# A change to a kernel

A Trainium2 kernel in raw Bass. Each change is traced through the code before it is run; then its result is given, and at the end why.

## The inputs

From the reference program:

~~~python
kernel_name = 'mk_xattn_ffn_d2_seqx_r8_2e4a65'
~~~

The reference program's inputs, by name, type and shape:

~~~text
x: float32 [16, 128, 128]
ctx_768: float32 [16, 128, 96]
L0_xattn_wq: float32 [128, 128]
L0_xattn_bq: float32 [128]
L0_xattn_wk: float32 [96, 128]
L0_xattn_bk: float32 [128]
L0_xattn_wv: float32 [96, 128]
L0_xattn_bv: float32 [128]
L0_xattn_wo: float32 [128, 128]
L0_xattn_bo: float32 [128]
L0_ffn_gate_w: float32 [8, 128]
L0_ffn_We: float32 [8, 128, 128]
L1_xattn_Wq: float32 [128, 1024]
L1_xattn_Wk: float32 [96, 1024]
L1_xattn_Wv: float32 [96, 1024]
L1_xattn_Wo: float32 [1024, 128]
L1_xattn_bo: float32 [128]
L1_xattn_q_down: float32 [128, 32]
L1_xattn_q_up: float32 [32, 1024]
L1_xattn_q_alpha: float32 [1]
L1_xattn_k_down: float32 [96, 32]
L1_xattn_k_up: float32 [32, 1024]
L1_xattn_k_alpha: float32 [1]
L1_xattn_v_down: float32 [96, 32]
L1_xattn_v_up: float32 [32, 1024]
L1_xattn_v_alpha: float32 [1]
L1_xattn_o_down: float32 [1024, 32]
L1_xattn_o_up: float32 [32, 128]
L1_xattn_o_alpha: float32 [1]
L1_xattn_Wk_ipa: float32 [96, 1024]
L1_xattn_Wv_ipa: float32 [96, 1024]
L1_ffn_router_w1: float32 [128, 128]
L1_ffn_router_w2: float32 [128, 16]
L1_ffn_w1: float32 [16, 128, 256]
L1_ffn_w2: float32 [16, 128, 256]
L1_ffn_w3: float32 [16, 256, 128]
~~~

## The kernel

This version passes the check below. Parts that the changes do not touch are left out, as marked.

~~~python
from contextlib import ExitStack
import concourse.bass as bass
from concourse import mybir
F32 = mybir.dt.float32
BF16 = mybir.dt.bfloat16
I32 = mybir.dt.int32
ALU = mybir.AluOpType
ACT = mybir.ActivationFunctionType
X = mybir.AxisListType.X
B, S, D = 16, 128, 128
C = 96
H = 16
D0 = D // H
D1 = 64
ID = H * D1
RANK = 32
IPA = 4
# ... lines 18 to 23 left out
CH = 4
NCH = H // CH
BANK = 512
def named(make, prefix, names):
    return type(prefix, (), {name: make(f"{prefix}_{name}") for name in names.split()})
def after(eng, sem, value):
    if not isinstance(value, int) or value >= 1:
        eng.wait_ge(sem, value)
def there(b):
    return not isinstance(b, int) or 0 <= b < B
def there_expert(e):
    return not isinstance(e, int) or e < E1
def pipelined(eng, body, before_last=None):
    for b in (-1, 0, 1):
        body(b, b % 2)
    with eng.Fori(0, (B - 4) // 4) as i:
        for k in range(4):
            body(i * 4 + (k + 2), k % 2)
    for b in (B - 2, B - 1, B):
        if b == B - 1 and before_last:
            before_last()
        body(b, b % 2)
def build_program(nc, T, out):
    with ExitStack() as ctx:
        def sb(name, shape, dt=F32):
# ... lines 49 to 60 stand in the diff
        ident_bf = sb("ident_bf", [128, 128], BF16)
        pick = sb("pick", [H, H, 128], BF16)
        minus_half = sb("minus_half", [128, B])
        x_all = sb("x_all", [128, B, D])
        ctx_all = sb("ctx_all", [128, B, C])
        stats = sb("stats", [128, B, 6])
        mv = sb("mv", [128, B, 2])
        veps = sb("veps", [128, B])
        rstd = sb("rstd", [128, B, 1])
# ... lines 70 to 89 left out
        early = Arena("early", 15872)
        late = Arena("late", 11776)
        wide = Arena("wide", 8192)
        ctx_in = sb("ctx_in", [128, 2, 128])
        xn = sb("xn", [128, 2, D])
        xT = sb("xT", [128, 2, 128])
        cT = sb("cT", [128, 2, 128])
        qT = sb("qT", [128, 2, 128])
        q_bf = sb("q_bf", [128, 2, 128], BF16)
# ... lines 99 to 111 stand in the diff
        pT = sb("pT", [128, 2, CH, 128])
        rsum = sb("rsum", [128, 2, H])
        o = wide.take([128, 2, ID])
        oT = wide.take([128, 2, 8, 128])
        attn1_slots = late.at
        wq0 = early.take([D, D])
        wk0 = early.take([C, D])
# ... lines 119 to 126 stand in the diff
        lower = sb("lower", [128, E0, E0])
        ys = early.take([128, 2, E0, D])
        ysum = sb("ysum", [128, 2, D])
        attn0_end, early.at = early.at, 0
        xn0 = early.take([128, B, D])
        xT0 = early.take([128, B, 128])
        lg = early.take([128, B, E0])
        beat = early.take([128, B, E0, E0])
        tie = early.take([128, B, E0, E0])
        nbeat = early.take([128, B, E0])
        top0 = early.take([128, B])
        ew = early.take([128, B, E0])
# ... lines 139 to 143 left out
        early.at = attn0_end
# ... lines 145 to 155 left out
        ipa_pT = sb("ipa_pT", [H * IPA + 1, 2, 128])
# ... lines 157 to 160 left out
        ext = late.take([C + RANK, 2, C])
# ... lines 162 to 187 left out
        xT4, hT4 = (kT[:, n, :, :].rearrange("p (n k) t -> p n k t", n=4) for n in range(2))
        oh = kT
# ... lines 190 to 193 left out
        ex_sum = sb("ex_sum", [128, 2, 1])
        top = sb("top", [128, 2, CAP])
        top_at = sb("top_at", [128, 2, CAP], mybir.dt.uint32)
        top_at_f = sb("top_at_f", [128, 2, CAP])
        slot_at = sb("slot_at", [128, B, EG])
# ... lines 199 to 210 stand in the diff
                            "smax maxed negT negT_sb score exp pv rsum o oTr0 oTr1 oT_sb proj x_new stats "
                            "ipa_score ipa_step ipa_sub ipa_exp ipa_p ipa_turn ipa_pT")
        R = named(sem, "r", "wide count xn tr xT hid h logit step ex turned slot")
        G = named(sem, "g", "xn row turned oh got xg")
        X1 = named(sem, "x", "w0 w1 w2 w3 gv silu h eo eo_act eo_dve")
        w_in = (X1.w0, X1.w1, X1.w2, X1.w3)
        Y = named(sem, "y", "sum x_new stored")
        turn_bank = [bank[n] for n in (0, 3, 4, 7)]
        def down_rows(n):
            return slice(0, RANK) if n == 0 else slice(C, C + RANK)
# ... lines 221 to 223 left out
        def engines_meet(eng, n):
            eng.drain().then_inc(phase_end, 1)
            eng.wait_ge(phase_end, 5 * n)
        def act_exp(act, Z, keys, width, b, j):
            act.wait_ge(Z.score, b * NCH + j + 1)
            after(act, Z.pv, b * NCH + j - 1)
            act.activation(pT[0:keys, j % 2, :, :], blocks(SCB[j % 2], keys), ACT.Exp,
                           scale=float(width) ** -0.5).then_inc(Z.exp, 1)
        def dve_max(dve, Z, f, j, column, keys):
            dve.wait_ge(Z.smax, f * NCH + j + 1)
            after(dve, Z.negT, f)
            dve.tensor_reduce(negmax[:, column:column + CH], blocks(MAXB)[:, :, 0:keys], X, ALU.max,
                              negate=True).then_inc(Z.maxed, 1)
        def dve_negmaxT(dve, Z, f, uf, to):
            dve.wait_ge(Z.negT, f + 1)
            dve.tensor_copy(negmaxT[0:H, uf, :], to[0:H, 0:128]).then_inc(Z.negT_sb, 1)
        def dve_xn(dve, Z, b, u):
            dve.tensor_scalar(xn[:, u, :], x_all[:, b, :], mv[:, b, 0:1], rstd[:, b, :],
                              ALU.subtract, ALU.mult).then_inc(Z.xn, 1)
        def dve_residual(dve, Z, t, add):
            dve.tensor_tensor(x_all[:, t, :], add, x_all[:, t, :], ALU.add).then_inc(Z.x_new, 1)
# ... lines 245 to 264 stand in the diff
        def experts(eng, first, body):
            first(0, 0, 0)
            with eng.Fori(0, EG - 1) as i:
                for q in range(4):
# ... lines 269 to 273 left out
        def eo_got(q, half, n):
            return bank[4 + 2 * (q % 2) + half][32 * n:32 * n + 32, 0:2 * D].rearrange("p (k d) -> p k d", k=2)
        def eo_rows(g, q, half, n):
            return eo_all[32 * q:32 * q + 32, :, :, :].rearrange("p (h k n) g d -> p h n g k d", h=2, k=2)[:, half, n, g, :, :]
        @block.sync
        def _(sp):
            def load(first, end, x_done, ctx_done):
# ... lines 281 to 296 stand in the diff
                sp.dma_start(w[0:rows, :], T["L1_xattn_" + name]).then_inc(got.attn1, 16)
            sp.dma_start(wo1[:, :, :], T["L1_xattn_Wo"].rearrange("(c p) n -> p c n", p=128)).then_inc(got.attn1, 16)
            sp.dma_start(ipa_v[H * IPA:H * IPA + 1, :, :], T["L1_xattn_bo"].rearrange("(a b n) -> a b n", a=1, b=1)
                         .broadcast_to((1, B, D))).then_inc(got.attn1, 16)
            for n, name in enumerate("qkvo"):
                sp.dma_start(alpha[:, n:n + 1], T[f"L1_xattn_{name}_alpha"].rearrange("(a n) -> a n", a=1)
                             .broadcast_to((128, 1))).then_inc(got.attn1, 16)
            for n, (name, rows) in enumerate((("q", D), ("k", C), ("v", C))):
                sp.dma_start(down[0:rows, n, :], T[f"L1_xattn_{name}_down"]).then_inc(got.attn1, 16)
                sp.dma_start((up_q[:, :], wk1[C:C + RANK, :], wv1[C:C + RANK, :])[n], T[f"L1_xattn_{name}_up"])\
                    .then_inc(got.attn1, 16)
            sp.dma_start(down_o[:, :, :], T["L1_xattn_o_down"].rearrange("(c p) r -> p c r", p=128)).then_inc(got.attn1, 16)
            sp.dma_start(up_o[:, :], T["L1_xattn_o_up"]).then_inc(got.attn1, 16)
            sp.dma_start(ctx_ipa[:, :], T["ctx_768"][:, ORG:S, :].rearrange("b j c -> b j c")).then_inc(got.attn1, 16)
            sp.dma_start(wki[:, :], T["L1_xattn_Wk_ipa"]).then_inc(got.attn1, 16)
            sp.dma_start(wvi[:, :], T["L1_xattn_Wv_ipa"]).then_inc(got.attn1, 16)
# ... lines 313 to 341 left out
        def _(pool):
            pool.memset(minus_half[:, :], -0.5).then_inc(made.consts, 1)
            pool.memset(ident[:, :], 0.0).then_inc(made.ident, 1)
            pool.memset(ident_bf[:, :], 0.0).then_inc(made.ident, 1)
            pool.wait_ge(made.ident, 2)
            for m in (ident, ident_bf):
                pool.affine_select(out=m[:, :], in_=m[:, :], compare_op=ALU.not_equal, fill=1.0, base=0,
                                   pattern=[[-1, 128]], channel_multiplier=1).then_inc(made.ident, 1)
            pool.memset(hmask[:, :], 1.0).then_inc(made.hmask, 1)
            for base, way in ((0, 1), (D0 - 1, -1)):
                pool.wait_ge(made.hmask, 1 if way == 1 else 2)
                pool.affine_select(out=hmask[:, :], in_=hmask[:, :], compare_op=ALU.is_ge, fill=0.0, base=base,
                                   pattern=[[-D0 * way, H]], channel_multiplier=way).then_inc(made.hmask, 1)
            pool.memset(negmax[:, :], 0.0).then_inc(made.consts, 1)
            pool.tensor_copy(ext[:, :, :], ident[:, 0:C].unsqueeze(1).broadcast_to((128, 2, C))).then_inc(made.ext, 1)
            def rstds(n, first, end):
                pool.wait_ge(ln.veps, 2 * n - 1 if first == 0 else 2 * n)
# ... lines 359 to 388 stand in the diff
            pool.memset(ipa_kT, 0.0).then_inc(W.zeros, 1)
            pool.memset(ipa_vT, 0.0).then_inc(W.zeros, 1)
            pool.memset(lower[:, :, :], 1.0).then_inc(F.lower, 1)
            pool.wait_ge(F.lower, 1)
# ... lines 393 to 395 left out
            pool.memset(mT[C:128, :, :], 0.0).then_inc(made.pad, 1)
            pool.wait_ge(made.pad, 2)
            pool.wait_ge(W.made, 19)
            pool.memset(v1[:, :, :, D1:D1 + 1], 1.0)
            rstds(3, 0, B - 2)
            rstds(3, B - 2, B)
            engines_meet(pool, 2)
            def body(b, u):
                f, uf = b + 1, 1 - u
                if isinstance(b, int) and b == -1:
                    pool_ctx(pool, Z, 0, 0)
                    pool_ctx(pool, Z, 1, 1)
                if there(b + 2) and not (isinstance(b, int) and b == -1):
                    pool_ctx(pool, Z, b + 2, u)
# ... lines 410 to 416 left out
            pool.tensor_copy(rw2_wide[:, :].rearrange("p (b n) -> p b n", b=8)[:, :, 0:E1],
                             rw2[:, :].unsqueeze(1).broadcast_to((D, 8, E1))).then_inc(R.wide, 1)
            rstds(4, 0, B - 2)
            rstds(4, B - 2, B)
            engines_meet(pool, 3)
            def body(b, u):
                pool.wait_ge(R.tr, 4)
                after(pool, G.got, b - 1)
                pool.tensor_copy(xn[:, u, :], xn_all[:, b, :]).then_inc(G.xn, 1)
            body(0, 0)
            body(1, 1)
            with pool.Fori(0, B // 2 - 1) as i:
                body(i * 2 + 2, 0)
                body(i * 2 + 3, 1)
            engines_meet(pool, 4)
# ... lines 432 to 439 stand in the diff
                    dve.bn_aggr(mv[:, b, :], stats[:, b, :]).then_inc(ln.mv, 1)
                dve.wait_ge(ln.mv, (n - 1) * B + end)
                dve.tensor_scalar(veps[:, first:end], mv[:, first:end, 1], EPS, None, ALU.add).then_inc(ln.veps, 1)
            def first_statistics(first, end, loaded):
                dve.wait_ge(loaded, 16)
# ... lines 445 to 505 stand in the diff
            dve.tensor_copy(gateT[:, :], TB[:, 0:E0]).then_inc(F.gateT, 1)
            dve.wait_ge(F.lower, 2)
            normalize(xn0, B - 2, B, 4, F.xn)
            steps = 0
            def step(ins):
                nonlocal steps
                steps += 1
                ins.then_inc(F.step, 1)
# ... lines 514 to 516 left out
            step(dve.tensor_copy(lg[:, :, :], PB[0][:, 0:B * E0].rearrange("p (b e) -> p b e", b=B)))
# ... lines 518 to 532 left out
            def body(b, u):
                t, half = b - 1, E0 // 2
# ... lines 535 to 562 left out
            def norm(b, u, j):
                dve.wait_ge(Z.pv, b * NCH + j + 1)
                got_o = OB[j % 2][:, 0:CH * (D1 + 1)].rearrange("p (h d) -> p h d", h=CH)
                sums = rsum[:, u, CH * j:CH * j + CH]
                dve.reciprocal(sums, got_o[:, :, D1]).then_inc(Z.rsum, 1)
                dve.wait_ge(Z.rsum, b * NCH + j + 1)
                dve.tensor_tensor(o[:, u, CH * D1 * j:CH * D1 * (j + 1)].rearrange("p (h d) -> p h d", h=CH),
                                  got_o[:, :, 0:D1], sums.unsqueeze(2).broadcast_to((128, CH, D1)), ALU.mult)\
                    .then_inc(Z.o, 1)
# ... lines 572 to 687 left out
            def body(b, u):
                after(dve, G.turned, b - 1)
                for g in range(EG):
                    ins = dve.tensor_scalar(oh_bf[:, u, g, :], count[:, :], slot_at[:, b, g:g + 1], None, ALU.is_equal)
                ins.then_inc(G.row, 1)
# ... lines 693 to 703 left out
            def body(e, g, q):
                if there_expert(e + 1):
                    gated(e + 1, g, q + 1)
                for k in range(EG):
                    dve.tensor_scalar(ohw[:, e, k, :], count[:, :], slot_at[:, e, k:k + 1],
                                      slot_w[:, e, k:k + 1], ALU.is_equal, ALU.mult)
                dve.wait_ge(X1.eo, e + 1)
                for n in range(4):
                    ins = dve.tensor_copy(eo_rows(g, q, 1, n), eo_got(q, 1, n))
                ins.then_inc(X1.eo_dve, 1)
# ... lines 714 to 716 left out
            with dve.Fori(0, B // 2) as i:
                for u in range(2):
                    b = i * 2 + u
                    dve.wait_ge(Y.sum, b + 1)
                    dve.tensor_tensor(x_all[:, b, :], bank[u][:, 0:D], x_all[:, b, :], ALU.add).then_inc(Y.x_new, 1)
        @block.scalar
# ... lines 723 to 756 stand in the diff
                act.activation(xT0[:, 4 * n:4 * n + 4, :], blocks(turn_bank[n]), ACT.Copy).then_inc(F.xT, 1)
            act.wait_ge(F.step, 3)
            act.activation(ew[:, :, :], ew[:, :, :], ACT.Exp).then_inc(F.ex, 1)
            act.wait_ge(got.attn1, 16 * 20)
            act.activation(alpha[:, :], alpha[:, :], ACT.Copy, scale=1.0 / RANK).then_inc(W.alpha, 1)
            act.wait_ge(W.alpha, 1)
            act.wait_ge(W.turned, 3)
            act.wait_ge(made.ext, 1)
            for n, to in enumerate((downT[:, 0, :], ext[C:C + RANK, 0, :], ext[C:C + RANK, 1, :])):
                rows = down_rows(n)
                act.activation(to, blocks(PB[1])[rows, n, 0:(D, C, C)[n]], ACT.Copy, scale=alpha[rows, n:n + 1])\
                    .then_inc(W.downT, 1)
            for n in range(2):
                act.activation(downT[:, 1 + 4 * n:5 + 4 * n, :], blocks(SCB[n], RANK), ACT.Copy,
                               scale=alpha[0:RANK, 3:4]).then_inc(W.downT, 1)
# ... lines 772 to 808 left out
            for b in range(B):
                act.wait_ge(F.y, b + 1)
                after(act, F.ysum, b - 1)
                for e in range(E0 // 2):
                    act.activation(ys[:, b % 2, e, :], blocks((SCB, OB)[b % 2][0])[:, e, :], ACT.Copy,
                                   scale=ffn_w[:, b, e:e + 1]).then_inc(F.ys0, 1)
# ... lines 815 to 866 left out
            def body(b, u):
                t = b - 1
                if there(b):
                    act.wait_ge(G.turned, b + 1)
                    after(act, G.got, b - 1)
                    act.activation(oh[:, u, 0:4, 0:128], blocks(bank[u]), ACT.Copy).then_inc(G.oh, 1)
                if there(t):
                    act.wait_ge(G.got, t + 1)
                    act.activation(xgT[:, t, :, :], bank[2 + (1 - u)][:, :].rearrange("p (e s) -> p e s", e=E1), ACT.Copy)\
                        .then_inc(G.xg, 1)
# ... lines 877 to 884 left out
            def silus(e, g, q):
                for c in range(2):
                    act.wait_ge(X1.gv, 2 * e + c + 1)
                    after(act, X1.h, 2 * e + c - 1)
                    act.activation(sg[:, c, :], bank[2 * c][:, :], ACT.Silu).then_inc(X1.silu, 1)
            def body(e, g, q):
                if there_expert(e + 1):
                    silus(e + 1, g, q + 1)
                act.wait_ge(X1.eo, e + 1)
                for n in range(4):
                    ins = act.activation(eo_rows(g, q, 0, n), eo_got(q, 0, n), ACT.Copy)
                ins.then_inc(X1.eo_act, 1)
            act.drain().then_inc(X1.eo_act, 2)
            experts(act, silus, body)
            engines_meet(act, 5)
        @block.tensor
# ... lines 901 to 990 stand in the diff
            def logits(n):
                pe.wait_ge(F.xT, n + 1)
                for b in range(4 * n, 4 * n + 4):
                    mm = pe.matmul(PB[0][:, E0 * b:E0 * b + E0], xT0[:, b, :], gateT[:, :], start=True, stop=True)
                mm.then_inc(F.logit, 1)
            for n in range(4):
                pe.wait_ge(F.xn, 4 * n + 4)
# ... lines 998 to 1000 left out
                for k in range(4):
                    mm = pe.transpose(blocks(turn_bank[n])[:, k, :], xn0[:, 4 * n + k, :], ident[:, :])
                mm.then_inc(F.tr, 1)
# ... lines 1004 to 1014 left out
            def fold(s):
# ... lines 1016 to 1018 left out
                if s < 2:
                    for c in range(4):
                        part = slice(128 * (4 * s + c), 128 * (4 * s + c) + 128)
                        pe.matmul(blocks(to)[:, c, :], wq1[:, part], ident[:, :], start=True, stop=False)
                        mm = pe.matmul(blocks(to)[:, c, :], up_q[:, part], downT[:, 0, :], start=False, stop=True)
                elif s < 4:
                    for c in range(4):
                        part = slice(128 * (4 * (s - 2) + c), 128 * (4 * (s - 2) + c) + 128)
# ... lines 1027 to 1078 left out
            def maxima(f, uf, j):
                if j == 0:
                    pe.wait_ge(Z.x_bf, f + 1)
                pe.wait_ge(Z.k_bf, 2 * f + 1 + j // 2)
                after(pe, Z.maxed, f * NCH + j)
                pe.matmul(blocks(MAXB)[:, :, 0:ORG], x_bf[:, uf, :], k_bf[:, uf, CH * j:CH * j + CH, 0:ORG],
                          start=True, stop=True).then_inc(Z.smax, 1)
            def scores(b, u, j):
                if j == 0:
                    for s in (Z.negT_sb, Z.k0_sb, Z.k1_sb, Z.k2_sb, Z.k3_sb):
                        pe.wait_ge(s, b + 1)
                after(pe, Z.exp, b * NCH + j - 1)
                for g in range(CH):
                    h = CH * j + g
                    to = blocks(SCB[j % 2], ORG)[:, g, :]
                    pe.matmul(to, pick[0:H, h, 0:ORG], negmaxT[0:H, u, :], start=True, stop=False)
                    mm = pe.matmul(to, kT[:, u, h, 0:ORG], xT[:, u, :], start=False, stop=True)
                mm.then_inc(Z.score, 1)
            def values(b, u, j):
                pe.wait_ge(Z.exp, b * NCH + j + 1)
                if j == 0:
                    pe.wait_ge(Z.v0_sb, b + 1)
                    pe.wait_ge(Z.v1_sb, b + 1)
                after(pe, Z.o, b * NCH + j - 1)
                for g in range(CH):
                    mm = pe.matmul(OB[j % 2][:, (D1 + 1) * g:(D1 + 1) * (g + 1)], pT[0:ORG, j % 2, g, :],
                                   v1[0:ORG, u, CH * j + g, :], start=True, stop=True)
                mm.then_inc(Z.pv, 1)
# ... lines 1107 to 1273 left out
~~~

## The check

Each version is built for the chip and then run in the instruction-level simulator with its race detector on. The run must end, and the outputs must be finite and agree with the reference within bounds. A version can fail by a data race, a semaphore race, a deadlock, NaN or inf, wrong values, a read of memory that it has not written, or a refusal by the build. The simulator fills memory that was never written with NaN and refuses most reads of bytes that still belong to an earlier tile. The race detector takes semaphore waits and drains, with what follows from them, as order. Queue order serves between TensorE's matmuls and transposes, except in the row-tile case below; on another engine it does not order a compute instruction's write after an earlier compute instruction's read, whatever the distance. It also counts as data races, when nothing orders them, two engines on one PSUM bank and 32-partition quadrant, reads included; two matmuls from different row tiles of one tiling mode into one bank and quadrant; and two Pool instructions in which different Q7 cores both read or both write the same 16 partitions, the cores being counted from each operand's start partition. A wait on an engine's compute instruction covers its earlier compute instructions. Most reads of SBUF or PSUM bytes last written under another tensor's name are refused, padding included.

## Change 1, to the kernel above

~~~diff
--- before.py
+++ after.py
@@ -49,12 +49,17 @@
             return ctx.enter_context(nc.sbuf_tensor(name, shape, dt))
         def sem(name):
             return ctx.enter_context(nc.semaphore(name))
-        bank = [ctx.enter_context(nc.psum_tensor(f"bank{n}", [128, BANK], F32)) for n in range(8)]
+        banks = ctx.enter_context(nc.psum_tensor("bank", [128, 8, BANK], F32))
+        bank = [banks[:, n, :] for n in range(8)]
+        TURN0, OUT0 = bank[0], bank[1]
+        MAX0, SC0 = banks[:, 2:4, :], banks[:, 4:8, :]
         MAXB = bank[0]
         SCB = bank[1:3]
         OB = bank[3:5]
         PB = bank[5:7]
         TB = bank[7]
+        def tile_rows(i):
+            return slice(32 * i, 32 * i + 32)
         def blocks(b_, rows=128):
             return b_[0:rows, :].rearrange("p (g n) -> p g n", g=CH)
         ident = sb("ident", [128, 128])
@@ -99,13 +104,26 @@
         kT = wide.take([128, 2, H, S])
         x_bf = sb("x_bf", [128, 2, 128], BF16)
         k_bf = late.take([128, 2, H, 128], BF16)
-        qm = early.take([128, 2, H, 128])
-        km_bf = early.take([128, 2, H, 128], BF16)
-        vm = early.take([128, 2, 2, 8, 136])
+        qm0 = early.take([128, 4, CH, 128])
+        p0T = early.take([128, 2, CH, CH, 128])
+        vm0 = early.take([128, 5, CH, 128])
+        km0 = early.take([128, 3, CH, 128], BF16)
+        early.take([128, 1024])
         attn0_slots = early.at
-        o0T = sb("o0T", [64 + 1, 2, 2, 128])
-        rsum0 = sb("rsum0", [64, 2, 2, 128])
+        cT0 = kT[0:C, 0, :, :]
+        k0T = sb("k0T", [128, 4, 128])
+        q0T = sb("q0T", [128, 2, 128])
+        q0_bf = sb("q0_bf", [128, 3, 128], BF16)
+        xn_in = sb("xn_in", [128, 3, D])
+        negmax0 = sb("negmax0", [128, 2, 128], BF16)
+        negmax0T = sb("negmax0T", [128, 2, 128], BF16)
+        rsum0 = sb("rsum0", [128, 2, 128])
+        o0T = sb("o0T", [128, 2, 128])
         hmask = sb("hmask", [128, H])
+        own_row = sb("own_row", [128, CH])
+        first_row = sb("first_row", [128, CH])
+        own_col = sb("own_col", [128, CH, 128])
+        pick0 = sb("pick0", [128, CH, 128], BF16)
         v1 = late.take([128, 2, H, D1 + 1])
         negmax = sb("negmax", [128, 128], BF16)
         negmaxT = sb("negmaxT", [128, 2, 128], BF16)
@@ -119,8 +137,10 @@
         bq0 = sb("bq0", [128, 1])
         bk0 = sb("bk0", [128, 1])
         wv0 = early.take([C, D])
-        bv0 = early.take([128, D])
-        wo0 = early.take([64 + 1, 2, D])
+        bv0 = sb("bv0", [128, 1])
+        bv0_wide = early.take([128, 128])
+        bias0 = early.take([128, D])
+        wo0 = early.take([128, D])
         gate_in = sb("gate_in", [E0, D])
         gateT = early.take([D, E0])
         we = early.take([D, E0, D])
@@ -199,12 +219,12 @@
         slot_w = sb("slot_w", [128, B, EG])
         ipa_v_dram = nc.dram_tensor("ipa_v_scratch", (B, 2 * IPA, 8, D), F32, kind="Internal").ap()
         block = ctx.enter_context(nc.Block())
-        made = named(sem, "made", "ext consts ident pick hmask vm0 vm1 ones pad")
+        made = named(sem, "made", "ext consts ident pick hmask masks cols bias_w bias_p bias ones pad")
         got = named(sem, "got", "x0 x ctx0 ctx attn0 ffn0 attn1 ipa route stored")
         ln = named(sem, "ln", "stats mv veps rstd")
         phase_end = sem("phase_end")
-        A = named(sem, "a", "ctx_in xn tr xc_T qk qm km km_pool v q_sb k_sb v_sb q_bf k_bf smax maxed negT negT_sb "
-                            "score exp pv rsum o oTr oT_sb proj x_new stats")
+        A = named(sem, "a", "ctx_tr cT xn xb tr xT qkv q_sb q_bf k_sb vm km qm smax maxed negT negT_sb "
+                            "score exp pv rsum o proj x_new stats")
         F = named(sem, "f", "gate_tr gateT lower xn tr xT logit step ex slot y ys0 ys1 ysum x_new stats")
         W = named(sem, "w", "turned downT alpha zeros made taken out back")
         Z = named(sem, "z", "ctx_in xn tr xc_T x_bf k0 k1 k2 k3 v0 v1 k0_sb k1_sb k2_sb k3_sb v0_sb v1_sb k_bf "
@@ -245,20 +265,10 @@
             dve.wait_ge(Z.x_new, t + 1)
         def dve_stats(dve, Z, t):
             dve.bn_stats(stats[:, t, :], x_all[:, t, :]).then_inc(Z.stats, 1)
-        def pe_transpose_in(pe, Z, to, f, uf, freed):
-            pe.wait_ge(Z.xn, f + 1)
-            pe.wait_ge(Z.ctx_in, f + 1)
-            after(pe, Z.v_sb, freed)
-            pe.transpose(to[:, 0:128], xn[:, uf, :], ident[:, :])
-            pe.transpose(to[:, 128:256], ctx_in[:, uf, :], ident[:, :]).then_inc(Z.tr, 1)
         def act_transposed_in(act, Z, of, f, uf):
             act.wait_ge(Z.tr, f + 1)
             act.activation(xT[:, uf, :], of[:, 0:128], ACT.Copy).then_inc(Z.xc_T, 1)
             act.activation(cT[:, uf, :], of[:, 128:256], ACT.Copy).then_inc(Z.xc_T, 1)
-        def empty_values(eng, u, made_vm):
-            eng.memset(vm[:, u, :, :, :], 0.0).then_inc(made_vm, 1)
-            eng.wait_ge(made_vm, 1)
-            eng.memset(vm[:, u, :, :, 64:64 + D0], 1.0).then_inc(made_vm, 1)
         def pool_ctx(pool, Z, b, u):
             after(pool, Z.tr, b - 1)
             pool.tensor_copy(ctx_in[:, u, 0:C], ctx_all[:, b, :]).then_inc(Z.ctx_in, 1)
@@ -281,16 +291,15 @@
                 sp.dma_start(x_all[:, first:end, :], T["x"][first:end, :, :].rearrange("b s d -> s b d")).then_inc(x_done, 16)
                 sp.dma_start(ctx_all[:, first:end, :], T["ctx_768"][first:end, :, :].rearrange("b s c -> s b c"))\
                     .then_inc(ctx_done, 16)
-            load(0, 2, got.x0, got.ctx0)
+            load(0, 4, got.x0, got.ctx0)
             sp.dma_start(wq0[:, :], T["L0_xattn_wq"]).then_inc(got.attn0, 16)
             sp.dma_start(wk0[:, :], T["L0_xattn_wk"]).then_inc(got.attn0, 16)
-            for bias, name in ((bq0, "L0_xattn_bq"), (bk0, "L0_xattn_bk")):
+            for bias, name in ((bq0, "L0_xattn_bq"), (bk0, "L0_xattn_bk"), (bv0, "L0_xattn_bv")):
                 sp.dma_start(bias[:, :], T[name].rearrange("(p a) -> p a", a=1)).then_inc(got.attn0, 16)
             sp.dma_start(wv0[:, :], T["L0_xattn_wv"]).then_inc(got.attn0, 16)
-            sp.dma_start(bv0[:, :], T["L0_xattn_bv"].rearrange("(a n) -> a n", a=1).broadcast_to((128, D))).then_inc(got.attn0, 16)
-            sp.dma_start(wo0[0:64, :, :], T["L0_xattn_wo"].rearrange("(a p) n -> p a n", a=2)).then_inc(got.attn0, 16)
-            sp.dma_start(wo0[64:65, 1, :], T["L0_xattn_bo"].rearrange("(a n) -> a n", a=1)).then_inc(got.attn0, 16)
-            load(2, B, got.x, got.ctx)
+            sp.dma_start(wo0[:, :], T["L0_xattn_wo"]).then_inc(got.attn0, 16)
+            sp.dma_start(bias0[:, :], T["L0_xattn_bo"].rearrange("(a n) -> a n", a=1).broadcast_to((128, D))).then_inc(got.attn0, 16)
+            load(4, B, got.x, got.ctx)
             sp.dma_start(gate_in[:, :], T["L0_ffn_gate_w"]).then_inc(got.ffn0, 16)
             sp.dma_start(we[:, :, :], T["L0_ffn_We"].rearrange("e d m -> d e m")).then_inc(got.ffn0, 16)
             for w, rows, name in ((wq1, D, "Wq"), (wk1, C, "Wk"), (wv1, C, "Wv")):
@@ -359,30 +368,39 @@
                 pool.tensor_tensor(rstd[:, first:end, 0], veps[:, first:end], minus_half[:, first:end], ALU.pow)\
                     .then_inc(ln.rstd, 1)
             pool.memset(ctx_in[:, :, C:128], 0.0).then_inc(made.pad, 1)
-            pool.wait_ge(got.ctx0, 16)
-            pool_ctx(pool, A, 0, 0)
-            pool_ctx(pool, A, 1, 1)
-            rstds(1, 0, 2)
+            for g in range(CH):
+                cols = own_col[:, g, :].rearrange("p (i c) -> p i c", i=4)
+                pool.memset(cols, 0.0).then_inc(made.cols, 1)
+                pool.wait_ge(made.cols, 2 * g + 1)
+                pool.memset(cols[:, :, D0 * g:D0 * g + D0], 1.0).then_inc(made.cols, 1)
+            rstds(1, 0, 4)
+            pool.memset(negmax0[:, :, :], 0.0).then_inc(made.consts, 1)
             pool.memset(pick[:, :, :], 0.0).then_inc(made.pick, 1)
             pool.wait_ge(made.pick, 1)
             pool.affine_select(out=pick[:, :, :], in_=pick[:, :, :], compare_op=ALU.not_equal, fill=1.0,
                                base=0, pattern=[[-1, H], [0, 128]], channel_multiplier=1).then_inc(made.pick, 1)
-            def body(b, u):
-                f, uf = b + 1, 1 - u
-                if isinstance(b, int) and b == 0:
-                    empty_values(pool, 1, made.vm1)
-                    rstds(1, 2, B)
-                    pool.wait_ge(got.ctx, 16)
-                if there(f):
-                    pool.wait_ge(A.k_sb, f + 1)
-                    after(pool, A.smax, (f - 1) * NCH)
-                    half = (128, H // 2, 128)
-                    pool.tensor_tensor(km_bf[:, uf, H // 2:H, :], kT[:, uf, 0, :].unsqueeze(1).broadcast_to(half),
-                                       hmask[:, H // 2:H].unsqueeze(2).broadcast_to(half), ALU.mult)\
-                        .then_inc(A.km_pool, 1)
-                if there(b + 2) and not (isinstance(b, int) and b == -1):
-                    pool_ctx(pool, A, b + 2, u)
-            pipelined(pool, body)
+            wide0 = (128, CH, 128)
+            own_rows = own_row[:, :].unsqueeze(2).broadcast_to(wide0)
+            pool.wait_ge(made.masks, 1)
+            pool.wait_ge(made.bias, 1)
+            def body(b):
+                a, c = b + 4, b + 3
+                if b == -3:
+                    rstds(1, 4, B)
+                if there(a):
+                    pool.wait_ge(A.xn, a + 1)
+                    pool.tensor_tensor(x_all[:, a, :], x_all[:, a, :], bias0[:, :], ALU.add).then_inc(A.xb, 1)
+                if there(c):
+                    pool.wait_ge(A.k_sb, c + 1)
+                    after(pool, A.smax, 2 * (c - 2))
+                    pool.tensor_tensor(km0[:, c % 3, :, :], k0T[:, c % 4, :].unsqueeze(1).broadcast_to(wide0), own_rows,
+                                       ALU.mult).then_inc(A.km, 1)
+                    pool.wait_ge(A.q_sb, c + 1)
+                    after(pool, A.score, 2 * (c - 3))
+                    pool.tensor_tensor(qm0[:, c % 4, :, :], q0T[:, c % 2, :].unsqueeze(1).broadcast_to(wide0), own_rows,
+                                       ALU.mult).then_inc(A.qm, 1)
+            for b in range(-4, B):
+                body(b)
             rstds(2, 0, B - 2)
             rstds(2, B - 2, B)
             engines_meet(pool, 1)
@@ -432,8 +450,7 @@
             engines_meet(pool, 5)
         @block.vector
         def _(dve):
-            for ones in (o0T[64:65, :, :, :], ipa_pT[H * IPA:H * IPA + 1, :, :]):
-                dve.memset(ones, 1.0).then_inc(made.ones, 1)
+            dve.memset(ipa_pT[H * IPA:H * IPA + 1, :, :], 1.0).then_inc(made.ones, 1)
             def variances(stats_done, n, first, end):
                 dve.wait_ge(stats_done, end)
                 for b in range(first, end):
@@ -445,61 +462,75 @@
                 for b in range(first, end):
                     dve_stats(dve, ln, b)
                 variances(ln.stats, 1, first, end)
-            first_statistics(0, 2, got.x0)
+            first_statistics(0, 4, got.x0)
+            dve.wait_ge(made.hmask, 3)
+            dve.tensor_reduce(own_row[:, :], hmask[:, :].rearrange("p (i g) -> p g i", g=CH), X, ALU.add)\
+                .then_inc(made.masks, 1)
+            dve.wait_ge(made.ident, 4)
+            dve.tensor_reduce(first_row[:, :], ident[:, :].rearrange("p (i r) -> p r i", i=4)[:, 0:CH, :], X, ALU.add)\
+                .then_inc(made.masks, 1)
+            dve.wait_ge(made.masks, 2)
+            dve.tensor_copy(pick0[:, :, :], first_row[:, :].unsqueeze(2).broadcast_to((128, CH, 128))).then_inc(made.masks, 1)
+            def xn0_of(b):
+                dve.tensor_scalar(xn_in[:, b % 3, :], x_all[:, b, :], mv[:, b, 0:1], rstd[:, b, :],
+                                  ALU.subtract, ALU.mult).then_inc(A.xn, 1)
             dve.wait_ge(ln.rstd, 1)
-            dve_xn(dve, A, 0, 0)
-            empty_values(dve, 0, made.vm0)
+            xn0_of(0)
             dve.wait_ge(got.attn0, 16 * 8)
-            dve.wait_ge(made.consts, 2)
-            dve.wait_ge(made.hmask, 3)
+            dve.tensor_copy(bv0_wide[:, :], bv0[:, :].broadcast_to((128, 128))).then_inc(made.bias_w, 1)
+            dve.wait_ge(made.bias_p, 1)
+            dve.tensor_tensor(bias0[:, :], OUT0[:, 0:D], bias0[:, :], ALU.add).then_inc(made.bias, 1)
+            dve.wait_ge(made.consts, 3)
+            dve.wait_ge(made.cols, 2 * CH)
             def normalize(to, first, end, rstds_done, done):
                 dve.wait_ge(ln.rstd, rstds_done)
                 for b in range(first, end):
                     dve.tensor_scalar(to[:, b, :], x_all[:, b, :], mv[:, b, 0:1], rstd[:, b, :],
                                       ALU.subtract, ALU.mult).then_inc(done, 1)
-            def norm(t, ut):
-                dve.wait_ge(A.pv, t * NCH + NCH)
-                dve.reciprocal(rsum0[:, ut, :, :], OB[ut][64:128, 0:256].rearrange("p (a n) -> p a n", a=2))\
-                    .then_inc(A.rsum, 1)
-                dve.wait_ge(A.rsum, t + 1)
-                dve.tensor_tensor(o0T[0:64, ut, :, :], OB[ut][0:64, 0:256].rearrange("p (a n) -> p a n", a=2),
-                                  rsum0[:, ut, :, :], ALU.mult).then_inc(A.o, 1)
-            def body(b, u):
-                f, t, uo = b + 1, b - 1, 1 - u
-                if isinstance(b, int) and b == 0:
-                    first_statistics(2, B, got.x)
+            def maxima(m, pair):
+                dve.wait_ge(A.smax, 2 * m + pair + 1)
+                after(dve, A.negT, m - 1)
+                to = negmax0[:, m % 2, :].rearrange("p (i r) -> p i r", i=4)[:, 2 * pair:2 * pair + 2, 0:CH]
+                dve.tensor_reduce(to, MAX0.rearrange("p i (g n) -> p i g n", g=CH), X, ALU.max, negate=True)\
+                    .then_inc(A.maxed, 1)
+            def body(b):
+                c, n, m, t, y = b + 3, b + 1, b + 2, b - 1, b - 2
+                if b == -3:
+                    first_statistics(4, B, got.x)
+                if there(n):
+                    dve.wait_ge(A.negT, n + 1)
+                    dve.tensor_copy(negmax0T[:, n % 2, :], OUT0[:, 256:384]).then_inc(A.negT_sb, 1)
+                if there(y):
+                    dve.wait_ge(A.proj, y + 1)
+                    dve.wait_ge(A.xb, y + 1)
+                    dve_residual(dve, A, y, OUT0[:, 384:512])
+                if there(m):
+                    maxima(m, 0)
+                if there(y):
+                    dve_stats(dve, A, y)
+                if there(c):
+                    dve.wait_ge(A.qkv, c + 1)
+                    dve.wait_ge(A.k_sb, c + 1)
+                    if there(b + 4):
+                        dve.wait_ge(A.xT, b + 5)
+                    dve.tensor_tensor(vm0[:, c % 5, :, :], TURN0[:, 384:512].unsqueeze(1).broadcast_to((128, CH, 128)),
+                                      own_col[:, :, :], ALU.mult).then_inc(A.vm, 1)
+                if b == -3:
+                    dve.wait_ge(ln.rstd, 2)
+                if there(b + 5):
+                    xn0_of(b + 5)
+                if there(m):
+                    maxima(m, 1)
                 if there(t):
-                    norm(t, uo)
-                if isinstance(b, int) and b == B:
-                    normalize(xn0, 0, B - 2, 3, F.xn)
-                if there(f):
-                    dve.wait_ge(A.q_sb, f + 1)
-                    dve.tensor_tensor(qm[:, uo, :, :], qT[:, uo, :].unsqueeze(1).broadcast_to((128, H, 128)),
-                                      hmask[:, :].unsqueeze(2).broadcast_to((128, H, 128)), ALU.mult)\
-                        .then_inc(A.qm, 1)
-                    if isinstance(f, int) and f < 2:
-                        dve.wait_ge((made.vm0, made.vm1)[f], 2)
-                    dve.wait_ge(A.v, f + 1)
-                    dve.tensor_tensor(vm[:, uo, :, :, 0:D0],
-                                      PB[1][:, 0:D].rearrange("p (a h d) -> p a h d", a=2, h=8),
-                                      bv0[:, :].rearrange("p (a h d) -> p a h d", a=2, h=8), ALU.add)\
-                        .then_inc(A.v_sb, 1)
-                if isinstance(b, int) and b == 0:
-                    dve.wait_ge(ln.rstd, 2)
-                if there(b + 2):
-                    dve_xn(dve, A, b + 2, u)
-                if there(t):
-                    dve.wait_ge(A.proj, t + 1)
-                    dve_residual(dve, A, t, TB[:, 0:D])
-                if there(f):
-                    dve_max(dve, A, f, 0, 0, S)
-                if there(t):
-                    dve_stats(dve, A, t)
-                if there(f):
-                    for j in range(1, NCH):
-                        dve_max(dve, A, f, j, CH * j, S)
-                    dve_negmaxT(dve, A, f, uo, TB)
-            pipelined(dve, body, lambda: variances(A.stats, 2, 0, B - 2))
+                    dve.wait_ge(A.pv, t + 1)
+                    dve.reciprocal(rsum0[:, t % 2, :], OUT0[:, 128:256]).then_inc(A.rsum, 1)
+                    dve.wait_ge(A.rsum, t + 1)
+                    dve.tensor_tensor(o0T[:, t % 2, :], OUT0[:, 0:128], rsum0[:, t % 2, :], ALU.mult).then_inc(A.o, 1)
+            for b in range(-4, B + 2):
+                if b == B:
+                    variances(A.stats, 2, 0, B - 2)
+                body(b)
+            normalize(xn0, 0, B - 2, 3, F.xn)
             variances(A.stats, 2, B - 2, B)
             engines_meet(dve, 1)
             dve.wait_ge(F.gate_tr, 1)
@@ -723,34 +754,29 @@
         def _(act):
             act.preload_act_table(ACT.Exp)
             act.wait_ge(got.attn0, 16 * 8)
-            act.wait_ge(made.hmask, 3)
-            def body(b, u):
-                f, uf = b + 1, 1 - u
-                if there(f):
-                    act_transposed_in(act, A, PB[1], f, uf)
-                if there(b):
-                    act_exp(act, A, S, D0, b, 0)
-                if there(f):
-                    act.wait_ge(A.qk, f + 1)
-                    act.activation(qT[:, uf, :], PB[0][:, 0:128], ACT.Identity, bias=bq0[:, :])\
-                        .then_inc(A.q_sb, 1)
-                    act.activation(q_bf[:, uf, :], PB[0][:, 0:128], ACT.Identity, bias=bq0[:, :])\
-                        .then_inc(A.q_bf, 1)
-                    act.activation(kT[:, uf, 0, :], PB[0][:, 128:256], ACT.Identity, bias=bk0[:, :])\
-                        .then_inc(A.k_sb, 1)
-                    act.wait_ge(A.k_sb, f + 1)
-                    for h in range(H // 2):
-                        if h == 4 and there(b):
-                            act_exp(act, A, S, D0, b, 1)
-                        ins = act.activation(km_bf[:, uf, h, :], kT[:, uf, 0, :], ACT.Copy, scale=hmask[:, h:h + 1])
-                        if h % CH == CH - 1:
-                            ins.then_inc(A.km, 1)
-                elif there(b):
-                    act_exp(act, A, S, D0, b, 1)
-                if there(b):
-                    act_exp(act, A, S, D0, b, 2)
-                    act_exp(act, A, S, D0, b, 3)
-            pipelined(act, body)
+            def body(b):
+                a, c, n = b + 4, b + 3, b + 4
+                if n < 4:
+                    act.wait_ge(A.ctx_tr, n + 1)
+                    act.activation(cT0[:, 4 * n:4 * n + 4, :], blocks(SC0[:, n, :], C), ACT.Copy).then_inc(A.cT, 1)
+                if there(a):
+                    act.wait_ge(A.tr, a + 1)
+                    act.activation(xT[:, a % 2, :], TURN0[:, 0:128], ACT.Copy).then_inc(A.xT, 1)
+                if there(c):
+                    act.wait_ge(A.qkv, c + 1)
+                    act.activation(k0T[:, c % 4, :], TURN0[:, 256:384], ACT.Identity, bias=bk0[:, :]).then_inc(A.k_sb, 1)
+                    after(act, A.qm, c - 1)
+                    act.activation(q0T[:, c % 2, :], TURN0[:, 128:256], ACT.Identity, bias=bq0[:, :]).then_inc(A.q_sb, 1)
+                    act.activation(q0_bf[:, c % 3, :], TURN0[:, 128:256], ACT.Identity, bias=bq0[:, :]).then_inc(A.q_bf, 1)
+                if there(b):
+                    after(act, A.pv, b - 1)
+                    for pair in range(2):
+                        act.wait_ge(A.score, 2 * b + pair + 1)
+                        act.activation(p0T[:, b % 2, 2 * pair:2 * pair + 2, :, :],
+                                       SC0[:, 2 * pair:2 * pair + 2, :].rearrange("p i (g n) -> p i g n", g=CH), ACT.Exp,
+                                       scale=float(D0) ** -0.5).then_inc(A.exp, 1)
+            for b in range(-4, B):
+                body(b)
             engines_meet(act, 1)
             for n in range(4):
                 act.wait_ge(F.tr, n + 1)
@@ -901,90 +927,82 @@
         def _(pe):
             pe.wait_ge(made.ident, 4)
             pe.wait_ge(made.pad, 1)
-            pe.wait_ge(made.ones, 2)
+            pe.wait_ge(made.ones, 1)
+            def turn_ctx(n):
+                pe.wait_ge(got.ctx0 if n == 0 else got.ctx, 16)
+                for k in range(4):
+                    mm = pe.transpose(blocks(SC0[:, n, :], C)[:, k, :], ctx_all[:, 4 * n + k, :], ident[:, :])
+                mm.then_inc(A.ctx_tr, 1)
+            def maxima(m, pair):
+                pe.wait_ge(A.km, m + 1)
+                pe.wait_ge(A.q_bf, m + 1)
+                after(pe, A.maxed, 2 * m + pair - (1 - pair))
+                for i in (2 * pair, 2 * pair + 1):
+                    mm = pe.matmul(MAX0[:, i % 2, :], q0_bf[tile_rows(i), m % 3, :], km0[tile_rows(i), m % 3, :, :],
+                                   start=True, stop=True)
+                mm.then_inc(A.smax, 1)
+            def scores(b):
+                pe.wait_ge(A.negT_sb, b + 1)
+                pe.wait_ge(A.qm, b + 1)
+                pe.wait_ge(A.cT, 4)
+                after(pe, A.exp, 2 * b)
+                for g in range(CH):
+                    for i in range(4):
+                        pe.matmul(SC0[:, i, 128 * g:128 * g + 128], pick0[tile_rows(i), g, :], negmax0T[tile_rows(i), b % 2, :],
+                                  start=(g == 0), stop=False)
+                for i in range(4):
+                    mm = pe.matmul(SC0[:, i, :], k0T[tile_rows(i), b % 4, :], qm0[tile_rows(i), b % 4, :, :],
+                                   start=False, stop=True)
+                    if i % 2 == 1:
+                        mm.then_inc(A.score, 1)
+            def values(t):
+                pe.wait_ge(A.exp, 2 * t + 2)
+                pe.wait_ge(A.vm, t + 1)
+                after(pe, A.negT_sb, min(t + 3, B))
+                after(pe, A.x_new, t)
+                for part, of in ((0, vm0[:, t % 5, :, :]), (128, own_col)):
+                    for g in range(CH):
+                        for i in range(4):
+                            mm = pe.matmul(OUT0[tile_rows(i), part:part + 128], of[:, g, tile_rows(i)],
+                                           p0T[:, t % 2, i, g, :], start=(g == 0), stop=(g == CH - 1))
+                mm.then_inc(A.pv, 1)
+            def body(b):
+                a, c, n, m, t, y = b + 4, b + 3, b + 1, b + 2, b - 1, b - 2
+                if b + 4 < 4:
+                    turn_ctx(b + 4)
+                after(pe, A.xT, min(a, B))
+                after(pe, A.vm, min(c, B))
+                if there(a):
+                    pe.wait_ge(A.xn, a + 1)
+                    pe.transpose(TURN0[:, 0:128], xn_in[:, a % 3, :], ident[:, :]).then_inc(A.tr, 1)
+                if there(c):
+                    pe.wait_ge(A.xT, c + 1)
+                    pe.wait_ge(A.cT, c // 4 + 1)
+                    pe.matmul(TURN0[:, 256:384], wk0[:, :], cT0[:, c, :], start=True, stop=True)
+                    pe.matmul(TURN0[:, 128:256], wq0[:, :], xT[:, c % 2, :], start=True, stop=True)
+                    pe.matmul(TURN0[:, 384:512], cT0[:, c, :], wv0[:, :], start=True, stop=True).then_inc(A.qkv, 1)
+                after(pe, A.o, min(y + 1, B))
+                if there(n):
+                    pe.wait_ge(A.maxed, 2 * n + 2)
+                    pe.matmul(OUT0[:, 256:384], negmax0[:, n % 2, :], ident_bf[:, :], start=True, stop=True)\
+                        .then_inc(A.negT, 1)
+                if there(y):
+                    pe.matmul(OUT0[:, 384:512], o0T[:, y % 2, :], wo0[:, :], start=True, stop=True).then_inc(A.proj, 1)
+                if there(m):
+                    maxima(m, 0)
+                if there(b):
+                    scores(b)
+                if there(m):
+                    maxima(m, 1)
+                if there(t):
+                    values(t)
             pe.wait_ge(got.attn0, 16 * 8)
-            def maxima(f, uf, j):
-                if j < 2:
-                    pe.wait_ge(A.km, 2 * f + j + 1)
-                else:
-                    pe.wait_ge(A.km_pool, f + 1)
-                after(pe, A.maxed, f * NCH + j)
-                pe.matmul(blocks(MAXB), q_bf[:, uf, :], km_bf[:, uf, CH * j:CH * j + CH, :],
-                          start=True, stop=True).then_inc(A.smax, 1)
-            def scores(b, u, j):
-                if isinstance(b, int) and b == 0:
-                    pe.wait_ge(made.pick, 2)
-                if j == 0:
-                    pe.wait_ge(A.negT_sb, b + 1)
-                    pe.wait_ge(A.qm, b + 1)
-                    pe.wait_ge(A.k_sb, b + 1)
-                after(pe, A.exp, b * NCH + j - 1)
-                for g in range(CH):
-                    h = CH * j + g
-                    to = blocks(SCB[j % 2])[:, g, :]
-                    pe.matmul(to, pick[0:H, h, :], negmaxT[0:H, u, :], start=True, stop=False)
-                    mm = pe.matmul(to, kT[:, u, 0, :], qm[:, u, h, :], start=False, stop=True)
-                mm.then_inc(A.score, 1)
-            def values(b, u, j):
-                pe.wait_ge(A.exp, b * NCH + j + 1)
-                if isinstance(b, int) and b == 0:
-                    pe.wait_ge(made.vm0, 2)
-                if j == 0:
-                    pe.wait_ge(A.v_sb, b + 1)
-                    after(pe, A.o, b - 1)
-                half = j // 2
-                for g in range(CH):
-                    h = CH * (j % 2) + g
-                    own = vm[:, u, half, :, :].rearrange("p h c -> p (h c)")[:, 128 * h:128 * h + 128]
-                    mm = pe.matmul(OB[u][:, half * 128:half * 128 + 128], own, pT[:, j % 2, g, :],
-                                   start=(h == 0), stop=(h == 7))
-                mm.then_inc(A.pv, 1)
-            def body(b, u):
-                f, t, uo = b + 1, b - 1, 1 - u
-                if there(f):
-                    pe_transpose_in(pe, A, PB[1], f, uo, f)
-                if there(b):
-                    scores(b, u, 0)
-                if there(f):
-                    pe.wait_ge(A.xc_T, 2 * f + 2)
-                    after(pe, A.km, 2 * f)
-                    pe.matmul(PB[0][:, 0:128], wq0[:, :], xT[:, uo, :], start=True, stop=True)
-                    pe.matmul(PB[0][:, 128:256], wk0[:, :], cT[0:C, uo, :], start=True, stop=True).then_inc(A.qk, 1)
-                    pe.matmul(PB[1][:, 0:D], cT[0:C, uo, :], wv0[:, :], start=True, stop=True).then_inc(A.v, 1)
-                if there(b):
-                    scores(b, u, 1)
-                if there(t):
-                    pe.wait_ge(A.o, t + 1)
-                    if there(f):
-                        after(pe, A.negT_sb, f)
-                    pe.matmul(TB[:, 0:D], o0T[0:64, uo, 0, :], wo0[0:64, 0, :], start=True, stop=False)
-                    pe.matmul(TB[:, 0:D], o0T[:, uo, 1, :], wo0[:, 1, :], start=False, stop=True).then_inc(A.proj, 1)
-                if there(b):
-                    values(b, u, 0)
-                if there(f):
-                    maxima(f, uo, 0)
-                if there(b):
-                    scores(b, u, 2)
-                if there(f):
-                    maxima(f, uo, 1)
-                if there(b):
-                    values(b, u, 1)
-                if there(f):
-                    maxima(f, uo, 2)
-                if there(b):
-                    scores(b, u, 3)
-                if there(f):
-                    maxima(f, uo, 3)
-                if there(b):
-                    values(b, u, 2)
-                if there(f):
-                    after(pe, A.x_new, f - 1)
-                    pe.wait_ge(A.maxed, f * NCH + NCH)
-                    pe.matmul(TB[0:H, 0:128], negmax[:, 0:H], ident_bf[:, :], start=True, stop=True)\
-                        .then_inc(A.negT, 1)
-                if there(b):
-                    values(b, u, 3)
-            pipelined(pe, body)
+            pe.wait_ge(made.bias_w, 1)
+            pe.matmul(OUT0[:, 0:D], bv0_wide[:, :], wo0[:, :], start=True, stop=True).then_inc(made.bias_p, 1)
+            pe.wait_ge(made.masks, 3)
+            pe.wait_ge(made.bias, 1)
+            for b in range(-4, B + 2):
+                body(b)
             engines_meet(pe, 1)
             pe.wait_ge(got.ffn0, 32)
             pe.transpose(TB[:, 0:E0], gate_in[:, :], ident[0:E0, 0:E0]).then_inc(F.gate_tr, 1)
~~~

### Trace

Step 1. The diff, hunk by hunk.
- PSUM becomes one tensor `banks`. TURN0 is bank 0, OUT0 is bank 1, MAX0 is banks 2-3 and SC0 is banks 4-7.
- SBUF: new qm0, p0T, vm0 and km0 in `early`; cT0 is a view of kT; new k0T, q0T, q0_bf, xn_in, negmax0, negmax0T, rsum0, o0T and masks.
- Weights: bv0 becomes [128,1]; bv0_wide, bias0 and wo0 go in `early`.
- Semaphores: the `made` and A names change. Helpers pe_transpose_in and empty_values are removed.
- sync: load(0,4), eight attn0 DMAs, load(4,B).
- Pool: own_col, rstds split at 4, negmax0 memset, km0, qm0 and the bias added into x_all.
- Vector: masks, bias0, and a body over b from -4 to B+1.
- Scalar: cT0, xT, k0T, q0T, q0_bf, p0T.
- Tensor: turn_ctx, row-tiled maxima and scores, column-tiled values, the qkv matmuls, negT and proj.

Step 2. Arena space. Old: qm 4096 + km_bf 2048 + vm 4352 = 10496 floats. New: 2048 + 4096 + 2560 + 768 + 1024 = 10496. The weights change from 128 + 256 to 128 + 128 + 128, so `early` is unchanged. The separate sb tensors grow by a few KiB; the total cannot be formed from the printed lines.

Step 3. DMA count. The attn0 increments are wq, wk, three biases, wv, wo and bias0, which is 8, matching `16 * 8`. made.consts gets minus_half, negmax and negmax0, which is 3, matching `made.consts, 3`. made.cols gets 2 per g, which is 8 = 2*CH.

Step 4. Does the start deadlock? Vector computes the statistics of 0..3, Pool does rstds(1,0,4), and Vector runs xn0_of(0) and then bv0_wide (bias_w). PE writes OUT0 (bias_p), Vector adds (bias), and Pool and PE go on. At b=-4 PE does turn_ctx(0) and tr(0), needing xn 1, and Scalar copies. At b=-3 Vector runs first_statistics(4,B), Pool gives rstd 2, and Vector reaches xn0_of(2). No cycle appears in these first trips.

Step 5. Are the row tiles safe? scores sends row tile i to bank 4+i only, so no two row tiles share a bank there. In it, g=0 starts and clears the bank's bits; g=1..3 find clear bits in their own columns and overwrite; the k0T matmul then adds. maxima puts i=0 and i=2 in bank 2. Pair 1 waits `2 * m + pair - (1 - pair)` = 2m+1, so pair 0 has been read. For pair 0 the same line asks only 2m-1, one short of the read of pair 1 of m-1. The earlier `pe.wait_ge(A.maxed, 2 * n + 2)` with n = m-1 asks 2m, which closes it.

Step 6. values. Output rows are `tile_rows(i)` with K=128, so these are column tiles in different quadrants. Part 0 finishes its four g before part 128 starts and clears bits, so no open group is cut.

Step 7. Bank 0, TURN0, PE against Scalar. On PE, `pe.transpose(TURN0[:, 0:128], ...)` increments A.tr. Next, with only `pe.wait_ge(A.xT, c + 1)` and `pe.wait_ge(A.cT, c // 4 + 1)` between, come the three matmuls into TURN0. Run b=-3: a=1, c=0. PE transposes for a=1 and tr becomes 2. It then waits xT >= 1, which the copy of a=0 gave, and cT >= 1, from n=0. It writes TURN0[:, 256:384].

Scalar at b=-3 waits tr >= 2 and reads TURN0[:, 0:128] for a=1, giving xT = 2. Does anything make PE wait for xT 2 first? `after(pe, A.xT, min(a, B))` asks 1. So the k matmul and the Scalar read follow the same transpose and nothing orders them. The columns are disjoint, yet both use bank 0 and all four quadrants. The Trainium skill's PSUM page says two engines on one bank and quadrant collide even at disjoint columns. This is a conflict.

A middle trip, b=4: a=8, c=7. PE asks xT >= 8 and the read gives 9, so the gap repeats.

Step 8. Bank 0, Scalar against Vector. After A.k_sb for c, Scalar reads TURN0[:, 128:256] twice, for q0T and q0_bf. Vector's vm0 multiply reads TURN0[:, 384:512] after `dve.wait_ge(A.qkv, c + 1)`, `dve.wait_ge(A.k_sb, c + 1)` and `dve.wait_ge(A.xT, b + 5)`. The xT copy comes before k_sb on Scalar, so the last wait adds nothing there. No wait names A.q_sb or A.q_bf. At c=0 Vector may read while Scalar does the q reads. Reads against reads on one bank and quadrant count, so this is a second unordered pair.

Step 9. Bank 1, OUT0. PE issues negT(n) into columns 256:384, then proj(y) into 384:512 with no wait between. Vector waits `A.negT, n + 1` and copies 256:384. At b=2, n=3 and y=0: Vector's copy needs negT 4, and proj(0) may be writing the bank. `after(pe, A.negT_sb, min(t + 3, B))` guards only values, which comes later. At the last such trip, b=14 (n=15, y=12), the same holds. `after(pe, A.o, min(y + 1, B))` covers only Vector's earlier instructions, up to that o step.

Step 10. Remaining places. vm0 slot c%5 is rewritten after values(c-5), which the chain A.pv to Vector's o covers. p0T slot b%2 waits `after(act, A.pv, b - 1)`, so values(b-2) is done. Pool's x_all add waits A.xn, after the statistics read, and the residual waits A.xb. One PSUM input per Vector instruction is kept. No refusal by the build follows from the printed lines.

Step 11. Weighing. Values and start-up counts look right, and no deadlock was found. Three PSUM bank pairs lack any order. The first met is at b=-3, the k matmul into TURN0 against Scalar's xT copy, followed by the Scalar and Vector reads of TURN0 and later negT's copy against proj. They do not depend on a schedule, since the missing wait is structural. The forecast is a data race on a PSUM bank.

Verdict before the run: it fails with a data race (chance of passing: 4 in 100).

### Result

The version failed with a data race.

~~~text
PsumBankConflict: PSUM bank conflict (core 0): Activation READ(bank) and the earlier PE WRITE(bank) both use PSUM bank 0, partitions 0-31, and nothing orders them: the earlier instruction is PE instruction #14 and engine Activation is only synchronized with PE instructions through #11.
Prior Instruction I-3536 :  PE Matmult out=[dt.float32@bank_set+384:[[4096, 128], [1, 128]]] in=[dt.float32@early_set+10752:[[15872, 96], [1, 128]], dt.float32@wide_set:[[8192, 96], [1, 128]]] start_tensor_calc=True stop_tensor_calc=True tile_size=(128, 128) tile_position=(0, 0)  update:S[a_qkv]++1
Current Instruction I-2473 : ACT Activation wait:S[a_tr]>=2 out=[dt.float32@xT_set+128:[[256, 128], [1, 128]]] in=[dt.float32@bank_set:[[4096, 128], [1, 128]], 0, 1, 0] func=ActivationFunctionType.Copy  update:S[a_xT]++1
~~~

## Trying a fix

Step 7 found this pair: Activation's xT copy, waiting `a_tr` >= 2, against PE #14, here the v matmul at `bank_set+384`, synchronized only through #11. PE needs A.xT through a. Steps 8 and 9 name the sibling slips, mended here with A.q_bf and with proj before negT.

~~~diff
--- before.py
+++ after.py
@@ -511,5 +511,5 @@
                 if there(c):
                     dve.wait_ge(A.qkv, c + 1)
-                    dve.wait_ge(A.k_sb, c + 1)
+                    dve.wait_ge(A.q_bf, c + 1)
                     if there(b + 4):
                         dve.wait_ge(A.xT, b + 5)
@@ -977,5 +977,5 @@
                     pe.transpose(TURN0[:, 0:128], xn_in[:, a % 3, :], ident[:, :]).then_inc(A.tr, 1)
                 if there(c):
-                    pe.wait_ge(A.xT, c + 1)
+                    pe.wait_ge(A.xT, min(a + 1, B))
                     pe.wait_ge(A.cT, c // 4 + 1)
                     pe.matmul(TURN0[:, 256:384], wk0[:, :], cT0[:, c, :], start=True, stop=True)
@@ -983,10 +983,10 @@
                     pe.matmul(TURN0[:, 384:512], cT0[:, c, :], wv0[:, :], start=True, stop=True).then_inc(A.qkv, 1)
                 after(pe, A.o, min(y + 1, B))
+                if there(y):
+                    pe.matmul(OUT0[:, 384:512], o0T[:, y % 2, :], wo0[:, :], start=True, stop=True).then_inc(A.proj, 1)
                 if there(n):
                     pe.wait_ge(A.maxed, 2 * n + 2)
                     pe.matmul(OUT0[:, 256:384], negmax0[:, n % 2, :], ident_bf[:, :], start=True, stop=True)\
                         .then_inc(A.negT, 1)
-                if there(y):
-                    pe.matmul(OUT0[:, 384:512], o0T[:, y % 2, :], wo0[:, :], start=True, stop=True).then_inc(A.proj, 1)
                 if there(m):
                     maxima(m, 0)
~~~

Each new wait names work that depends on nothing behind it: the xT copy needs only its transpose, and the q reads need older qm products. The count is capped at B for the last trip. PE's next transpose waits A.vm, which now also covers Scalar's q reads. With proj first, A.negT covers both OUT0 writes before Vector reads. No space is added. The risk is a further fault in the left-out lines or in wrong values that the race hid. Chance of passing: 82 in 100.

The patched version passed the check.

The run confirms that the three edits together pass; it tests none alone, and the version was not run on a chip. They cure the fault with real order and keep the bank layout. Given up are, among others, the overlap of the xT copy with the three matmuls, and of vm0 with the q reads. The forecast's "the xT copy needs only its transpose" is false: earlier Scalar work and, for b < 0, `A.ctx_tr` precede it.

## Why change 1 failed

Two engines may not be on one PSUM bank and quadrant at once, even at disjoint columns: the check says so, and the Trainium skill's PSUM page agrees. Before the change `pe.wait_ge(A.xc_T, 2 * f + 2)` made PE wait for the same trip's transposed copies before it wrote PB[1] again. On a chip an overlap gives `PSUM_COLLISION`, status 1004, and mostly wrong data for the reader.

The trace in hindsight. The forecast of a data race on a PSUM bank was right, and step 7 decided it. Step 11 names the k matmul as the partner; the message prints the v matmul, from the same group of three that step 7 covers.

The first run did not reach the pairs of steps 8 and 9. The patched version has neither: vm0 waits for A.q_bf, and where a trip has both, proj is issued before negT, so Vector's wait on A.negT covers it. The three pairs that step 11 counts are one short: before the patch PE's next transpose into TURN0 waited for A.vm, and Vector's vm0 had waited only for A.k_sb, so nothing ordered that transpose after Scalar's q reads. The wait for A.q_bf closes this pair too. The pass also bears out steps 4 and 5 on start-up and row tiles. Step 2 left the SBUF total open; the program did build.

To carry over. When several results are packed into one PSUM bank, check that waits order every two accesses by different engines to one bank and quadrant, directly or through a chain, whatever the columns and reads against reads included. A reader's wait for the matmul that made its own columns does not order it against the matmuls that PE issues next, nor against another engine's reads that PE had not waited for before that matmul.
